# A change to a kernel

A Trainium2 kernel in Tile for eight cores. Each change is traced through the code before it is run; then its result is given, and at the end why.

## The inputs

From the reference program:

~~~python
kernel_name = 'mk_adj_resnorm_d4_adj_r2_fe804f'
~~~

The reference program's inputs, by name, type and shape, before any split over the cores:

~~~text
x: bfloat16 [4096, 128]
adj: bfloat16 [4096, 4096]
L0_gnn_W: bfloat16 [128, 128]
L0_gnn_b: bfloat16 [128]
L1_gnn_gat_W: bfloat16 [3, 128, 128]
L1_gnn_gat_a: bfloat16 [3, 256, 1]
L1_gnn_edge_Wih: bfloat16 [384, 128]
L1_gnn_edge_Whh: bfloat16 [384, 128]
L1_gnn_edge_bih: bfloat16 [384]
L1_gnn_edge_bhh: bfloat16 [384]
L1_gnn_node_Wih: bfloat16 [384, 128]
L1_gnn_node_Whh: bfloat16 [384, 128]
L1_gnn_node_bih: bfloat16 [384]
L1_gnn_node_bhh: bfloat16 [384]
L2_gnn_W: bfloat16 [128, 128]
L2_gnn_bias: bfloat16 [128]
L2_gnn_b: bfloat16 [1]
L3_gnn_evals: bfloat16 [4096]
L3_gnn_t: bfloat16 [1]
~~~

## The kernel

This version passes the check below. Parts that the changes do not touch are left out, as marked.

~~~python
import math
import concourse.bass as bass
import concourse.tile as tile
from concourse import mybir
from concourse.kernels.custom_comms import mesh
AF = mybir.ActivationFunctionType
ALU = mybir.AluOpType
AX = mybir.AxisListType
BF = mybir.dt.bfloat16
F32 = mybir.dt.float32
I32 = mybir.dt.int32
RG = [list(range(8))]
G = 32
DELTA = 136.0
SHIFT = 68.0
HEAD = 10.0
COVER = G * DELTA - HEAD - 2.0
EPS = 1e-5
def input_shard_spec():
    return {}
ENG = mybir.EngineType
class K:
# ... lines 23 to 29 stand in the diff
    va = k.small.tile([128, 2, n, 2], F32, tag="l_va", name="l_va")
    rs = k.small.tile([128, 2, n, 2], F32, tag="l_rs", name="l_rs")
    t = {}
    def stats(*qs):
        st = {}
        for q in qs:
            t[q] = make(q)
        for q in qs:
            st[q] = k.small.tile([128, 6], F32, tag="l_st", name="l_st")
            nc.vector.bn_stats(st[q][:], t[q])
        for q in qs:
            nc.vector.bn_aggr(mv[:, q, :], st[q][:])
    def power(i):
        v = mv[:, 2 * i:2 * i + 2, 1]
        nc.vector.tensor_scalar(va[:, i, 0, :], v, EPS, None, ALU.add)
        if extra:
            nc.vector.tensor_scalar(va[:, i, 1, :], v, extra, None, ALU.mult)
        nc.gpsimd.tensor_tensor(rs[:, i], va[:, i], k.mhalf[:, 0:2 * n].rearrange("p (a b) -> p a b", a=n), ALU.pow)
# ... lines 48 to 65 stand in the diff
    a = [k.psa.tile([128, 128], F32, tag="a", name=name) for _ in range(2)]
    b = k.psw.tile([128, 2, 512], F32, tag="w", name=name)
    return [a[0][:], a[1][:], b[:, 0, 0:128], b[:, 1, 0:128]]
def warm(k, rhs, n):
    t = k.psa.tile([128, 512], F32, tag="a", name="warm")
    for _ in range(n):
        k.nc.tensor.matmul(t[:], k.idn[:], rhs, start=True, stop=True)
def transpose_weights(k, dst, src, n, eng=None):
    nc = k.nc
    pt = k.psw.tile([128, n, 128], BF, tag="w", name="ptw")
    for i in range(n):
        nc.tensor.transpose(pt[:, i, :], src[:, i, :], k.idn[:])
# ... lines 78 to 81 left out
def plan_attention(chains):
    share = {"D": 0.31, "A": 0.41, "P": 0.28}
    acc = {"D": 0.3, "A": 0.1, "P": 0.0}
    how = []
    for u in range(48):
        for x in acc:
            acc[x] += share[x]
        if u >= 45:
            acc["P"] -= 1.0
        best = max(acc, key=acc.get)
        acc[best] -= 1.0
        how.append(best)
    lat, switch = 0.13, 0.11
    best = None
    for need in (1, 2, 3):
        for limit in (6, 8):
# ... lines 98 to 104 stand in the diff
                t = free["PE"]
                fs = sorted(slots)
                ready = [x for x in queue["num"] if x[0] <= t]
                nf = sum(s <= t for s in fs) if nxt < 48 and nxt - done < limit else 0
                if nf and (cfg == "sel" or nf >= need or not ready):
                    cand.append((t, 0, "PE", "sel", nxt))
                elif ready:
                    cand.append((t, 0, "PE", "num", min(ready)[1]))
                else:
                    if queue["num"]:
                        x = min(queue["num"])
                        cand.append((max(t, x[0]), 0, "PE", "num", x[1]))
# ... lines 117 to 125 left out
                t, _, e, kind, u = min(cand)
                if kind == "x":
                    _, d, fn = chains[u][pos[u]]
# ... lines 129 to 150 left out
                else:
# ... lines 152 to 154 left out
                    if kind != "copy":
                        queue["num"].append((t + d + lat, u, "num"))
                    else:
                        queue["DVE" if how[u] == "A" else "Pool"].append((t + d + lat, u, how[u]))
                    if kind in ("copy", "D"):
                        slots.append(t + d + lat)
            end = max(free.values())
            if best is None or end < best[0]:
                best = (end, need, limit, evs)
    evs = sorted(best[3], key=lambda x: x[0])
    ends = {}
    for _, kind, u in evs:
# ... lines 167 to 187 stand in the diff
        v = slice(256 * i, 256 * i + 256)
        n = T["n"]
        return v, T["r"][:, v], T["h"][:, v], T["z"][:, v], T["m"][:, v], n[:, v], T["pn"][:, 0, v]
    def m1(i):
        v, r, h, z, m, n, p = half(i)
        nc.vector.scalar_tensor_tensor(m, r, 1.0, h, ALU.add, ALU.mult)
    def m2(i):
        v, r, h, z, m, n, p = half(i)
        nc.vector.tensor_tensor(m, p, m, ALU.add)
# ... lines 197 to 199 left out
    def d1(i):
        v, r, h, z, m, n, p = half(i)
        if add is not None:
            nc.gpsimd.tensor_tensor(h, n, add[:, v], ALU.add)
        nc.vector.tensor_tensor(m, hT[:, v], n, ALU.subtract)
    def d2(i):
        v, r, h, z, m, n, p = half(i)
        nc.vector.scalar_tensor_tensor(m, z, 1.0, m, ALU.add, ALU.mult)
# ... lines 208 to 217 stand in the diff
        ("DVE", 0.34, lambda: m2(0)),
        ("DVE", 0.34, lambda: m2(1)),
        ("ACT", 0.4, lambda: n1(0)),
        ("ACT", 0.4, lambda: n1(1)),
    ]
    for f in (d1, d2, d3):
        steps += [("DVE", 0.34, lambda f=f: f(0)), ("DVE", 0.34, lambda f=f: f(1))]
    return steps
def make_h0(k, w0, xl, b0):
    nc = k.nc
    w0t = k.big.tile([128, 128], BF, name="w0t")
    transpose_weights(k, w0t[:], w0, 1)
    xlT = k.big.tile([128, 512], BF, name="xlT")
    transpose_weights(k, xlT[:], xl, 4, nc.scalar)
    h0 = k.big.tile([128, 4, 128], F32, tag="h0", name="h0")
    ph = k.psw.tile([128, 4, 128], F32, tag="w", name="ph")
    for q in range(4):
        nc.tensor.matmul(ph[:, q, :], xlT[:, q * 128:(q + 1) * 128], w0t[:], start=True, stop=True)
    nc.vector.tensor_tensor(h0[:], ph[:], b0[:].unsqueeze(1).to_broadcast([128, 4, 128]), ALU.add)
    return h0
# ... lines 238 to 249 left out
        k.tc, k.nc, k.big, k.work, k.small, k.psw, k.psa, k.ph = tc, nc, big, work, small, psw, psa, ph
        body(k, ins, outs[0])
def body(k, ins, out):
    tc, nc, big, work, small, psw, psa = k.tc, k.nc, k.big, k.work, k.small, k.psw, k.psa
    adj, x = ins["adj"], ins["x"]
    pid = nc.partition_id()
    idn = big.tile([128, 128], BF, name="idn")
    k.idn = idn
# ... lines 258 to 262 left out
    nidn = big.tile([128, 128], BF, name="nidn")
    nc.vector.tensor_scalar(nidn[:], idn[:], -1.0, 1.0, ALU.mult, ALU.add)
    k.nidn = nidn
# ... lines 266 to 276 left out
    step = big.tile([96, 3, 4, G], BF, name="step")
    stepb = big.tile([96, 3, 4, G], BF, name="stepb")
    step96 = big.tile([96, 96], BF, name="step96")
    hsel = big.tile([96, 3], F32, name="hsel")
    w0 = big.tile([128, 1, 128], BF, name="w0")
    nc.scalar.dma_start(out=w0[:, 0, :], in_=ins["L0_gnn_W"][:, :])
# ... lines 283 to 288 stand in the diff
    ars = []
    for j in range(8):
# ... lines 291 to 298 stand in the diff
        nc.sync.dma_start(out=t[:], in_=ins["L1_gnn_" + nm][:, :].rearrange("(g o) i -> o g i", g=3))
        wsrc[nm] = t
    gw = big.tile([128, 3, 128], BF, name="gw")
    nc.sync.dma_start(out=gw[:], in_=ins["L1_gnn_gat_W"][:, :, :].rearrange("h i o -> i h o"))
# ... lines 303 to 310 left out
    nc.sync.dma_start(out=b2[:], in_=ins["L2_gnn_bias"][:].unsqueeze(0).to_broadcast([128, 128]))
# ... lines 312 to 330 left out
    ra = big.tile([7, 4], F32, name="ra")
    rb = big.tile([7, 4], F32, name="rb")
    for t, b in ((ra, 0), (rb, 3)):
        nc.gpsimd.memset(t[:], 1.0)
        nc.gpsimd.affine_select(t[:], t[:], pattern=[[1, 4]], compare_op=ALU.is_equal, fill=0.0, base=b, channel_multiplier=-1)
    nc.vector.tensor_tensor(ra[:], ra[:], rb[:], ALU.add)
    lev = big.tile([128, 3, G], F32, name="lev")
    levi = big.tile([128, 3, G], I32, name="levi")
    nc.gpsimd.iota(levi[:], pattern=[[0, 3], [1, G]], base=0, channel_multiplier=0)
    nc.vector.tensor_scalar(lev[:], levi[:], -DELTA, HEAD, ALU.mult, ALU.add)
    i24 = big.tile([24, 12], BF, name="i24")
    i24b = big.tile([24, 12], BF, name="i24b")
    for t, b in ((i24, 0), (i24b, -12)):
        nc.gpsimd.memset(t[:], 1.0)
        nc.gpsimd.affine_select(t[:], t[:], pattern=[[-1, 12]], compare_op=ALU.is_equal, fill=0.0, base=b, channel_multiplier=1)
# ... lines 346 to 372 stand in the diff
        nc.vector.tensor_reduce(rs[:], prs[:], axis=AX.X, op=ALU.add)
        nc.vector.tensor_scalar(rs[:], rs[:], 1.0, 1e-30, ALU.add, ALU.max)
        rr = big.tile([128, 4], F32, name="rr")
# ... lines 376 to 387 stand in the diff
            transpose_weights(k, t[:], wsrc[nm], 3)
            wt[nm] = t
        w2t = big.tile([128, 128], BF, name="w2t")
        transpose_weights(k, w2t[:], w2, 1)
        gwT = big.tile([128, 384], BF, name="gwT")
        transpose_weights(k, gwT[:], gw, 3)
        pb = psa.tile([128, 12], BF, tag="a", name="pb")
        nc.tensor.transpose(pb[:], bb[:], idn[0:12, 0:12])
# ... lines 396 to 399 left out
        nc.vector.tensor_tensor(bhalf[:, :, 0:2], bTv[:, :, 0, 0:2], bTv[:, :, 1, 0:2], ALU.add)
        nc.vector.tensor_copy(bhalf[:, :, 2:3], bTv[:, :, 1, 2:3])
        nc.vector.tensor_scalar(bhalf[:], bhalf[:], 0.5, None, ALU.mult)
        gb = [{"r": bhalf[:, i, 0:1], "z": bhalf[:, i, 1:2], "hn": bhalf[:, i, 2:3], "in": bT[:, 6 * i + 2:6 * i + 3]} for i in range(2)]
        b8 = small.tile([128, 1], F32, name="b8")
# ... lines 405 to 410 stand in the diff
        uv = big.tile([128, 2, 3], F32, name="uv")
        nc.vector.tensor_copy(uv[:], pu[:].rearrange("p h s -> p s h"))
        for j in range(8):
            junk = k.ph.tile([128, 2, 512], BF, tag="junk", name="junk", bufs=2, offset=32768)
            for q in range(2):
                nc.scalar.activation(junk[:], ars[j][:, 2 * q:2 * q + 2, :], AF.Relu, scale=-1.0, accum_out=negp[:, 2 * j + q:2 * j + q + 1])
        dv = big.tile([128, 4], F32, name="dv")
        dj = big.tile([128, 4, 128], BF, name="dj")
        def own(t, q):
            return t[:, bass.ds(pid * 4 + q, 1), q * 128:(q + 1) * 128]
        for q in range(4):
            nc.vector.tensor_tensor(own(mk, q), own(mk, q), nidn[:].unsqueeze(1), ALU.mult)
# ... lines 423 to 425 left out
        x1b = big.tile([128, 4, 128], BF, name="x1b")
# ... lines 427 to 430 left out
        for part in (order[:16], order[16:]):
            for q in range(4):
                for c in part:
                    nc.tensor.matmul(pas[q], at[:, c, q * 128:(q + 1) * 128], yt(c), start=False, stop=(c == 31))
        x1T = big.tile([128, 512], F32, tag="x1T", name="x1T")
        x1Tb = big.tile([128, 512], BF, name="x1Tb")
        px = psw.tile([128, 512], F32, tag="w", name="px")
        pf = psw.tile([128, 4, 6], F32, tag="w", name="pf")
        def make(q):
            t = work.tile([128, 128], F32, tag="pre", name="pre", bufs=4)
            nc.vector.scalar_tensor_tensor(t[:], pas[q], rr[:, q:q + 1], xl[:, q, :], ALU.mult, ALU.add)
            return t[:]
# ... lines 443 to 459 stand in the diff
        ng = small.tile([128, 1], F32, name="ng")
        nc.vector.reduce_sum(ng[:], negp[:], axis=AX.X)
        eloc = big.tile([128, 4, 4], F32, name="eloc")
        nc.vector.tensor_scalar(eloc[:, :, 3], ng[:].to_broadcast([128, 4]), 0.0, 1e30, ALU.is_gt, ALU.mult)
        pe = psa.tile([128, 4, 2, 3], F32, tag="a", name="pe")
        for q in range(4):
            for c in range(32):
                nc.tensor.matmul(pe[:, q, :, :], mk[:, c, q * 128:(q + 1) * 128], ffv[:, c, :, 0:3], start=(c == 0), stop=(c == 31))
        es = small.tile([128, 4, 3], F32, name="es")
        es1 = small.tile([128, 4, 3], F32, name="es1")
        nc.vector.tensor_copy(es1[:], pe[:, :, 1, :])
        nc.vector.tensor_tensor(es[:], pe[:, :, 0, :], es1[:], ALU.add)
        nc.vector.scalar_tensor_tensor(eloc[:, :, 0:3], es[:], 0.2, es[:], ALU.mult, ALU.max)
        eg = big.tile([128, 8, 16], F32, name="eg")
        gather(tc, eg[:], eloc[:].rearrange("p q h -> p (q h)"))
        pns = psa.tile([128, 512], F32, tag="a", name="pns")
        def support(a, b):
            for i in range(a, b):
                c = order[i]
                nc.tensor.matmul(pns[:], x1t(c), at[:, c, :], start=(i == 0), stop=(i == 31))
        support(0, 12)
        ega = eg[:].rearrange("p k (q h) -> p (k q) h", q=4)
        egv = ega[:, :, 0:3]
        st7 = small.tile([128, 7], F32, name="st7")
        nc.vector.tensor_reduce(st7[:, 0:3], egv.rearrange("p c h -> p h c"), axis=AX.X, op=ALU.max)
        nc.vector.tensor_reduce(st7[:, 3:6], egv.rearrange("p c h -> p h c"), axis=AX.X, op=ALU.min, negate=True)
        nc.vector.tensor_reduce(st7[:, 6:7], ega[:, :, 3], axis=AX.X, op=ALU.max)
        p7 = psw.tile([7, 128], F32, tag="w", name="p7")
        nc.tensor.transpose(p7[:], st7[:], idf[:])
        support(12, 15)
        c7 = small.tile([7, 1], F32, name="c7")
        nc.vector.tensor_reduce(c7[:], p7[:], axis=AX.X, op=ALU.max)
        c7b = big.tile([7, 128], F32, name="c7b")
        nc.vector.tensor_copy(c7b[:], c7[:].to_broadcast([7, 128]))
        pT = psw.tile([128, 96], F32, tag="w", name="pT")
        nc.tensor.matmul(pT[:], c7b[:], sel7[:], start=True, stop=True)
        support(15, 32)
        T = big.tile([128, 3, G], F32, name="T")
        nc.vector.tensor_tensor(T[:], pT[:].rearrange("p (h g) -> p h g", h=3), lev[:], ALU.add)
        U = k.ph.tile([128, 32, 3, G], BF, name="U", offset=30720)
        U2 = k.ph.tile([128, 3, 32, G], BF, name="U2", offset=24576)
        UT = big.tile([128, 3, 8, 128], BF, name="UT")
# ... lines 502 to 508 stand in the diff
            for h in range(3):
# ... lines 510 to 539 stand in the diff
        for h in range(3):
            p = pot0[:] if h == 0 else pot[:, h - 1, :]
            nc.tensor.matmul(p, step[:, h, :, :].rearrange("p j g -> p (j g)"), Fl[:], start=True, stop=True)
        nc.vector.tensor_copy(OHT[:, 0, 0:256], pot0[:, 0:256])
        nc.scalar.copy(OHT[:, 0, 256:512], pot0[:, 256:512])
        nc.vector.tensor_copy(OHT[:, 1, :], pot[:, 0, :])
        nc.scalar.copy(OHT[:, 2, :], pot[:, 1, :])
        ac = big.tile([128, 32, 512], BF, tag="mkac", name="ac")
        acols = adj[:, bass.ds(pid * 512, 512)].rearrange("(k p q) c -> p k q c", p=128, q=4)
        for j in range(8):
            nc.sync.dma_start(out=ac[:, 4 * j:4 * j + 4, :], in_=acols[:, j, :, :])
        nrm = [big.tile([128, 512], BF, name=f"nrm{h}") for h in range(3)]
        OH1 = big.tile([96, 512], BF, name="OH1")
        ZO = big.tile([96, 512], F32, name="ZO")
        D = big.tile([128, 12], F32, name="D")
        rD = big.tile([128, 12], F32, name="rD")
        r24 = big.tile([128, 24], BF, name="r24")
# ... lines 557 to 562 stand in the diff
        nc.vector.tensor_tensor(ZO[:], z[:], OH1[:], ALU.mult)
        def x_pD():
            P["pD"] = psa.tile([128, 4, 3], F32, tag="a", name="pD")
            for q in range(4):
                nc.tensor.matmul(P["pD"][:, q, :], ZO[:, q * 128:(q + 1) * 128], hsel[:], start=True, stop=True)
        def x_D():
            nc.vector.tensor_scalar(D[:], P["pD"][:].rearrange("p q h -> p (q h)"), 1e-32, None, ALU.max)
            nc.vector.reciprocal(rD[:], D[:])
            nc.vector.scalar_tensor_tensor(rD[:], D[:], 1e-31, rD[:], ALU.is_gt, ALU.mult)
            nc.vector.tensor_copy(r24[:, 0:12], rD[:])
            nc.vector.tensor_tensor(r24[:, 12:24], rD[:], r24[:, 0:12], ALU.subtract)
        def x_prt():
            P["prt"] = psa.tile([24, 128], BF, tag="a", name="prt")
            nc.tensor.transpose(P["prt"][:], r24[:], idn[:])
        def x_prd(h):
            P["prd"] = psa.tile([128, 512], F32, tag="a", name="prd")
            for q in range(4):
                i = 3 * q + h
                nc.tensor.matmul(P["prd"][:, q * 128:(q + 1) * 128], i24[:, i:i + 1].to_broadcast([24, 128]), rDT[:], start=True, stop=True)
        norms = [
            ("PE", 0.6, x_pD),
            ("DVE", 0.6, x_D),
            ("PE", 0.1, x_prt),
            ("DVE", 0.1, lambda: nc.vector.tensor_copy(rDT[:], P["prt"][:])),
        ]
# ... lines 588 to 594 stand in the diff
            if kind == "x":
                u()
                continue
            h, m = divmod(u, 16)
            av = at[:, 2 * m:2 * m + 2, :]
            if kind == "sel":
                ess[u] = psw.tile([128, 2, 512], F32, tag="w", name="esel")
# ... lines 602 to 605 left out
            elif kind == "copy":
                ecs[u] = k.ph.tile([128, 2, 512], BF, tag="ec", name="ec", bufs=6, offset=20480)
                nc.scalar.copy(ecs[u][:], ess[u][:])
            elif kind == "num":
                first, last = ends[h]
                if u == first:
                    pnum[h] = psa.tile([128, 512], F32, tag="a", name="pnum")
                for i in range(2):
                    nc.tensor.matmul(pnum[h][:], x1t(2 * m + i), eas[u][:, i, :], start=(u == first and i == 0), stop=(u == last and i == 1))
                if u == last:
                    nc.vector.tensor_tensor(nrm[h][:], pnum[h][:], rdb[h][:], ALU.mult)
            else:
# ... lines 618 to 634 stand in the diff
        pxn = psa.tile([128, 512], BF, tag="a", name="pxn")
        xnT = big.tile([128, 512], BF, name="xnT")
        pg = psw.tile([128, 512], F32, tag="w", name="pg")
        for q in range(4):
            nc.tensor.transpose(pg[:, q * 128:(q + 1) * 128], no[:, q * 128:(q + 1) * 128], idf[:])
        def make(q):
            t = work.tile([128, 128], F32, tag="pre", name="pre", bufs=4)
            nc.vector.scalar_tensor_tensor(t[:], pg[:, q * 128:(q + 1) * 128], dv[:, q:q + 1], x1[:, q, :], ALU.mult, ALU.add)
            return t[:]
        late = []
        def emit(q, t, mean, rstd, rnorm):
            nc.vector.tensor_scalar(xn[:, q, :], t, mean, rnorm, ALU.subtract, ALU.mult)
            nc.tensor.transpose(pxn[:, q * 128:(q + 1) * 128], xn[:, q, :], idn[:])
# ... lines 648 to 654 stand in the diff
            fn()
            nc.scalar.copy(x2b[:, q, :], x2[:, q, :])
        x2g = big.tile([128, 8, 512], BF, tag="gA", name="x2g")
        gather(tc, x2g[:], x2b[:].rearrange("p q f -> p (q f)"))
        x2v = x2g[:].rearrange("p k (q f) -> p (k q) f", q=4)
        for q in range(4):
            nc.vector.tensor_tensor(own(at, q), own(at, q), dj[:, q, :].unsqueeze(1), ALU.add)
        x2p = big.tile([128, 4, 128], F32, name="x2p")
        nc.gpsimd.tensor_tensor(x2p[:], x2[:], b2[:].unsqueeze(1).to_broadcast([128, 4, 128]), ALU.add)
        coef = big.tile([128, 4], F32, name="coef")
        nc.scalar.activation(coef[:], ev[:], AF.Exp, scale=tef[:, 0:1])
        warm(k, xnT[:], 8)
# ... lines 667 to 692 left out
        po = psw.tile([128, 512], F32, tag="w", name="po")
        prd2 = psw.tile([128, 4], F32, tag="w", name="prd2")
        for i in range(2):
            v = slice(256 * i, 256 * i + 256)
            nc.vector.tensor_copy(pds[:, v], pd2[:, v])
# ... lines 698 to 703 stand in the diff
        x3 = big.tile([128, 4, 128], F32, name="x3")
        x3b = big.tile([128, 4, 128], BF, name="x3b")
        def make(q):
            t = work.tile([128, 128], F32, tag="pre", name="pre", bufs=4)
            nc.vector.scalar_tensor_tensor(t[:], po[:, q * 128:(q + 1) * 128], rd2[:, q:q + 1], x2p[:, q, :], ALU.mult, ALU.add)
            return t[:]
        late = []
# ... lines 711 to 718 stand in the diff
        acv = ac[:].rearrange("p c (r s) -> p c s r", s=4)
        warm(k, x3b[:].rearrange("p q f -> p (q f)"), 2)
        pss = four_banks(k, "ps")
        for part in (order[:16], order[16:]):
# ... lines 723 to 734 stand in the diff
        for part in (order[:16], order[16:]):
            for q in range(4):
                for c in part:
                    nc.tensor.matmul(pos[q], at[:, c, q * 128:(q + 1) * 128], wgt(c), start=(c == 0), stop=(c == 31))
        def make(q):
            t = work.tile([128, 128], F32, tag="pre", name="pre", bufs=4)
            nc.vector.tensor_tensor(t[:], pos[q], x3[:, q, :], ALU.add)
# ... lines 742 to 753 stand in the diff
    flag = nc.values_load(fli[0:1, 0:1], min_val=0, max_val=1)
    CH = 1024
    with tc.If(flag != 0), tc.tile_pool(name="slowd", bufs=1, space=bass.MemoryType.DRAM) as dp:
        fd = dp.tile([6, 4096], F32, name="fd")
        ed = dp.tile([6, 4096], F32, name="ed")
        fs = ph.tile([128, 6, 32], F32, name="s_fs", offset=0)
# ... lines 760 to 790 stand in the diff
                nm = ph.tile([128, 1], F32, tag="s_nm", name="s_nm", bufs=1, offset=8256)
                rd = ph.tile([128, 1], F32, tag="s_rd", name="s_rd", bufs=1, offset=8288)
                pr = k.psa.tile([128, 128], F32, tag="a", name="s_pr")
                for step in range(2):
                    for j in range(4):
                        a = ar[:, j * CH:(j + 1) * CH]
                        eb = ph.tile([128, 2, CH], F32, tag="s_eb", name="s_eb", bufs=1, offset=8320)
                        for i in range(2):
                            nc.sync.dma_start(out=eb[:, i, :], in_=ed[3 * i + h, j * CH:(j + 1) * CH].unsqueeze(0).to_broadcast([128, CH]))
                        s0 = ph.tile([128, CH], F32, tag="s_s0", name="s_s0", bufs=1, offset=16512)
                        nc.vector.scalar_tensor_tensor(s0[:], a, 0.0, eb[:, 0, :], ALU.is_gt, ALU.mult)
                        nc.vector.scalar_tensor_tensor(eb[:, 1, :], a, 0.0, eb[:, 1, :], ALU.is_lt, ALU.mult)
                        nc.vector.tensor_tensor(s0[:], s0[:], eb[:, 1, :], ALU.add)
                        nc.vector.tensor_scalar(eb[:, 0, :], a, 0.0, -9e15, ALU.is_equal, ALU.mult)
                        nc.vector.tensor_tensor(s0[:], s0[:], eb[:, 0, :], ALU.add)
                        if step == 0:
                            nc.vector.reduce_max(mx[:, j:j + 1], s0[:], axis=AX.X)
                            continue
                        nc.scalar.activation(s0[:], s0[:], AF.Exp, bias=nm[:, 0:1], accum_out=sm[:, j:j + 1])
                        w = ph.tile([128, CH], BF, tag="s_w", name="s_w", bufs=1, offset=20608)
                        nc.vector.tensor_tensor(w[:], s0[:], a, ALU.mult)
                        wv = w[:].rearrange("p (k c s) -> p k s c", c=128, s=4)
                        pt = k.psw.tile([128, 8, 128], BF, tag="w", name="s_pt")
                        for i in range(8):
                            nc.tensor.transpose(pt[:, i, :], wv[:, i // 4, i % 4, :], k.idn[:])
                        wT = ph.tile([128, 8, 128], BF, tag="s_wT", name="s_wT", bufs=1, offset=22656)
                        nc.vector.tensor_copy(wT[:], pt[:])
                        for i in range(8):
                            c = 8 * j + i
                            nc.tensor.matmul(pr[:], wT[:, i, :], x1t(c), start=(c == 0), stop=(c == 31))
                    if step == 0:
                        nc.vector.tensor_reduce(nm[:], mx[:], axis=AX.X, op=ALU.max, negate=True)
                nc.vector.reduce_sum(rd[:], sm[:], axis=AX.X)
                nc.vector.reciprocal(rd[:], rd[:])
                o = ph.tile([128, 128], BF, tag="s_o", name="s_o", bufs=1, offset=24704)
# ... lines 826 to 829 stand in the diff
~~~

## The check

Each version is built for the chip and then run in the instruction-level simulator with its race detector on. The run must end, and the outputs must be finite and agree with the reference within bounds. A version can fail by a data race, a semaphore race, a deadlock, NaN or inf, wrong values, a read of memory that it has not written, or a refusal by the build. The simulator fills memory that was never written with NaN and refuses most reads of bytes that still belong to an earlier tile. Tile gives a tile its slot at its first write; tiles of one tag take their slots in the order in which the code first writes them, while other ready work may be reordered; a deadlock over slots is found when the kernel is built. The race detector takes semaphore waits and drains, with what follows from them, as order. Queue order serves between TensorE's matmuls and transposes, except in the row-tile case below; on another engine it does not order a compute instruction's write after an earlier compute instruction's read, whatever the distance. It also counts as data races, when nothing orders them, two engines on one PSUM bank and 32-partition quadrant, reads included; two matmuls from different row tiles of one tiling mode into one bank and quadrant; and two Pool instructions in which different Q7 cores both read or both write the same 16 partitions, the cores being counted from each operand's start partition. A wait on an engine's compute instruction covers its earlier compute instructions. Most reads of SBUF or PSUM bytes last written under another tensor's name are refused, padding included.

## Change 1, to the kernel above

~~~diff
--- before.py
+++ after.py
@@ -23,7 +23,7 @@
     pass
 def gather(tc, out, inp, pat="R p f -> S p R f"):
     mesh.tile_mesh_allgather_device(tc, out, inp, pat, replica_groups=RG)
-def layernorm4(k, make, emit, extra=None):
+def layernorm4(k, make, emit, extra=None, together=False, sent=None):
     nc = k.nc
     n = 2 if extra else 1
     mv = k.small.tile([128, 4, 2], F32, tag="l_mv", name="l_mv")
@@ -48,18 +48,30 @@
     def out(*qs):
         for q in qs:
             emit(q, t[q], mv[:, q, 0:1], *[rs[:, q // 2, j, q % 2:q % 2 + 1] for j in range(n)])
+    sent = sent or (lambda i: None)
     stats(0, 1)
     power(0)
-    stats(2)
-    out(0, 1)
-    stats(3)
-    power(1)
+    if together:
+        stats(2, 3)
+        power(1)
+        out(0, 1)
+        sent(0)
+    else:
+        stats(2)
+        out(0, 1)
+        sent(0)
+        stats(3)
+        power(1)
     out(2, 3)
-def gather_halves(k, tag, src, name):
-    g = k.big.tile([128, 2, 8, 256], BF, tag=tag, name=name)
-    for i in range(2):
-        gather(k.tc, g[:, i], src[:, 2 * i:2 * i + 2, :].rearrange("p q f -> p (q f)"))
-    return lambda c: g[:, (c % 4) // 2, c // 4, (c % 2) * 128:(c % 2) * 128 + 128]
+    sent(1)
+class Halves:
+    def __init__(self, k, tag, src, name):
+        self.k, self.src = k, src
+        self.g = k.big.tile([128, 2, 8, 256], BF, tag=tag, name=name)
+    def send(self, i):
+        gather(self.k.tc, self.g[:, i], self.src[:, 2 * i:2 * i + 2, :].rearrange("p q f -> p (q f)"))
+    def __call__(self, c):
+        return self.g[:, (c % 4) // 2, c // 4, (c % 2) * 128:(c % 2) * 128 + 128]
 def half_order():
     return [4 * kk + q for half in range(2) for kk in range(8) for q in (2 * half, 2 * half + 1)]
 def four_banks(k, name):
@@ -98,7 +110,7 @@
             free = {"PE": 0.0, "ACT": 0.0, "DVE": 0.0, "Pool": 0.0}
             slots = [0.0] * 3
             queue = {"ACT": [], "DVE": [], "Pool": [], "num": []}
-            pos, at_ = [0] * len(chains), [0.0] * len(chains)
+            pos, at_ = [0] * len(chains), [2.2, 0.5]
             nxt, done, cfg, evs = 0, 0, "num", []
             while done < 48 or any(p < len(c) for p, c in zip(pos, chains)):
                 cand = []
@@ -167,21 +179,24 @@
         if kind == "num":
             ends[u // 16] = (ends.get(u // 16, (u, u))[0], u)
     return [e[1:] for e in evs], ends
-def gru(k, sT, hT, wih, whh, b, dst, add=None):
+def gru(k, parts, hT, whh, b, dst, add=None):
     nc, work = k.nc, k.work
     T = {}
-    def mm():
+    def mm_h():
         prz = T["prz"] = k.psw.tile([128, 2, 512], F32, tag="w", name="prz")
         pn = T["pn"] = k.psw.tile([128, 2, 512], F32, tag="w", name="pn")
         nc.tensor.matmul(pn[:, 1, :], whh[:, 256:384], hT, start=True, stop=True)
         for g in range(2):
             nc.tensor.matmul(prz[:, g, :], whh[:, g * 128:(g + 1) * 128], hT, start=True, stop=False)
-        for g in range(2):
-            nc.tensor.matmul(prz[:, g, :], wih[:, g * 128:(g + 1) * 128], sT, start=False, stop=True)
-        nc.tensor.matmul(pn[:, 0, :], wih[:, 256:384], sT, start=True, stop=True)
         for nm in ("h", "r", "z", "m", "n"):
             T[nm] = work.tile([128, 512], F32, tag="g_" + nm, name="g_" + nm, bufs=1)
         T["s"] = T["h"] if add is not None else T["n"]
+    def mm_i(i):
+        w, s = parts[i]
+        last = i == len(parts) - 1
+        for g in range(2):
+            nc.tensor.matmul(T["prz"][:, g, :], w[:, g * 128:(g + 1) * 128], s, start=False, stop=last)
+        nc.tensor.matmul(T["pn"][:, 0, :], w[:, 256:384], s, start=(i == 0), stop=last)
     def act(dst_, src, fn, bias, scale=1.0):
         return lambda: nc.scalar.activation(T[dst_][:], src(), fn, bias=bias, scale=scale)
     def half(i):
@@ -208,10 +223,10 @@
     def d3(i):
         v, r, h, z, m, n, p = half(i)
         nc.vector.scalar_tensor_tensor(dst[:, v], m, 0.5, T["s"][:, v], ALU.mult, ALU.add)
-    steps = [
-        ("PE", 2.1, mm),
+    steps = [("PE", 0.9, mm_h), ("ACT", 0.57, act("h", lambda: T["pn"][:, 1, :], AF.Identity, b["hn"], 0.5))]
+    steps += [("PE", 0.9, lambda i=i: mm_i(i)) for i in range(len(parts))]
+    steps += [
         ("ACT", 0.57, act("r", lambda: T["prz"][:, 0, :], AF.Tanh, b["r"], 0.5)),
-        ("ACT", 0.57, act("h", lambda: T["pn"][:, 1, :], AF.Identity, b["hn"], 0.5)),
         ("DVE", 0.34, lambda: m1(0)),
         ("DVE", 0.34, lambda: m1(1)),
         ("ACT", 0.57, act("z", lambda: T["prz"][:, 1, :], AF.Tanh, b["z"], 0.5)),
@@ -283,6 +298,7 @@
     b0 = big.tile([128, 128], BF, name="b0")
     nc.scalar.dma_start(out=b0[:], in_=ins["L0_gnn_b"][:].unsqueeze(0).to_broadcast([128, 128]))
     xl = big.tile([128, 4, 128], BF, name="xl")
+    nc.sync.dma_start(out=xl[:], in_=x[bass.ds(pid * 512, 512), :].rearrange("(p q) f -> p q f", q=4))
     at = big.tile([128, 32, 512], BF, name="at")
     negp = big.tile([128, 16], F32, name="negp")
     arows = adj[bass.ds(pid * 512, 512), :].rearrange("(p q) c -> p q c", q=4)
@@ -291,8 +307,6 @@
         ar = k.ph.tile([128, 4, 512], BF, tag="ar", name="ar", bufs=8, offset=0)
         nc.sync.dma_start(out=ar[:], in_=arows[:, :, j * 512:(j + 1) * 512])
         ars.append(ar)
-        if j == 1:
-            nc.sync.dma_start(out=xl[:], in_=x[bass.ds(pid * 512, 512), :].rearrange("(p q) f -> p q f", q=4))
     wsrc = {}
     for nm in ("edge_Wih", "edge_Whh", "node_Wih", "node_Whh"):
         t = big.tile([128, 3, 128], BF, name="s_" + nm)
@@ -346,27 +360,32 @@
     nc.vector.tensor_tensor(i24[:], i24[:], i24b[:], ALU.add)
     wz = big.tile([128, 512], BF, tag="Fl", name="wz")
     nc.vector.memset(wz[:], 0.0)
-    warm(k, wz[:], 9)
+    def ordered():
+        return tc.manual_schedule(engines={ENG.PE, ENG.DVE, ENG.Activation, ENG.Pool})
     prs = psa.tile([128, 4, 8], F32, tag="a", name="prs")
     mk = big.tile([128, 32, 512], BF, tag="mkac", name="mk")
-    for j in range(8):
-        ar = ars[j]
-        pt = psw.tile([128, 4, 512], BF, tag="w", name="pt")
-        arv = ar[:].rearrange("p q (c s) -> p q s c", s=4)
-        for s in range(4):
-            for q in range(4):
-                nc.tensor.transpose(pt[:, s, q * 128:(q + 1) * 128], arv[:, q, s, :], idn[:])
-        nc.vector.tensor_copy(at[:, 4 * j:4 * j + 2, :], pt[:, 0:2, :])
-        nc.scalar.copy(at[:, 4 * j + 2:4 * j + 4, :], pt[:, 2:4, :])
+    def sums(j):
         for q in range(4):
             for s in range(4):
                 nc.tensor.matmul(prs[:, q, j:j + 1], at[:, 4 * j + s, q * 128:(q + 1) * 128], onesb[:, 0:1], start=(s == 0), stop=(s == 3))
-        if j == 2:
-            h0 = make_h0(k, w0, xl, b0)
-    for j in range(16):
-        nc.vector.tensor_scalar(mk[:, 2 * j:2 * j + 2, :], at[:, 2 * j:2 * j + 2, :], 0.0, None, ALU.is_gt)
-    def ordered():
-        return tc.manual_schedule(engines={ENG.PE, ENG.DVE, ENG.Activation, ENG.Pool})
+        for i in (2 * j, 2 * j + 1):
+            nc.vector.tensor_scalar(mk[:, 2 * i:2 * i + 2, :], at[:, 2 * i:2 * i + 2, :], 0.0, None, ALU.is_gt)
+    with ordered():
+        warm(k, wz[:], 4)
+        h0 = make_h0(k, w0, xl, b0)
+        warm(k, wz[:], 3)
+        for j in range(8):
+            ar = ars[j]
+            pt = psw.tile([128, 4, 512], BF, tag="w", name="pt")
+            arv = ar[:].rearrange("p q (c s) -> p q s c", s=4)
+            for s in range(4):
+                for q in range(4):
+                    nc.tensor.transpose(pt[:, s, q * 128:(q + 1) * 128], arv[:, q, s, :], idn[:])
+            nc.vector.tensor_copy(at[:, 4 * j:4 * j + 2, :], pt[:, 0:2, :])
+            nc.scalar.copy(at[:, 4 * j + 2:4 * j + 4, :], pt[:, 2:4, :])
+            if j:
+                sums(j - 1)
+        sums(7)
     order = half_order()
     with ordered():
         rs = big.tile([128, 4], F32, name="rs")
@@ -376,12 +395,13 @@
         nc.gpsimd.tensor_tensor(rr[:], rs[:], mhalf[:], ALU.pow)
         nc.vector.scalar_tensor_tensor(rr[:], rs[:], 2e-30, rr[:], ALU.is_gt, ALU.mult)
         yl = big.tile([128, 4, 128], BF, name="yl")
-        for q in (0, 2, 1, 3):
-            if q < 2:
+        yt = Halves(k, "gA", yl, "yg")
+        for q in range(4):
+            if q % 2:
+                nc.scalar.mul(yl[:, q, :], h0[:, q, :], rr[:, q:q + 1])
+                yt.send(q // 2)
+            else:
                 nc.vector.tensor_scalar(yl[:, q, :], h0[:, q, :], rr[:, q:q + 1], None, ALU.mult)
-            else:
-                nc.scalar.mul(yl[:, q, :], h0[:, q, :], rr[:, q:q + 1])
-        yt = gather_halves(k, "gA", yl, "yg")
         wt = {}
         for nm in ("edge_Wih", "edge_Whh", "node_Wih", "node_Whh"):
             t = big.tile([128, 384], BF, name="t_" + nm)
@@ -405,6 +425,11 @@
         nc.vector.tensor_scalar(b8[:], sc2[:, 0:1], 0.125, None, ALU.mult)
         tef = small.tile([128, 1], F32, name="tef")
         nc.vector.tensor_scalar(tef[:], sc2[:, 1:2], 1e-8, -1.0, ALU.max, ALU.mult)
+        wg3 = [big.tile([128, 384], BF, name=f"wg{h}") for h in range(3)]
+        for h in range(3):
+            p = psw.tile([128, 384], F32, tag="w", name="pwg")
+            nc.tensor.matmul(p[:], gwT[:, h * 128:(h + 1) * 128], wt["node_Wih"][:], start=True, stop=True)
+            nc.vector.tensor_scalar(wg3[h][:], p[:], 1.0 / 3.0, None, ALU.mult)
         pu = psa.tile([128, 3, 2], F32, tag="a", name="pu")
         for h in range(3):
             nc.tensor.matmul(pu[:, h, :], gwT[:, h * 128:(h + 1) * 128], ga[:, h, :], start=True, stop=True)
@@ -443,17 +468,22 @@
         def emit(q, t, mean, rstd):
             nc.vector.tensor_scalar(x1[:, q, :], t, mean, rstd, ALU.subtract, ALU.mult)
             nc.tensor.transpose(px[:, q * 128:(q + 1) * 128], x1[:, q, :], idf[:])
-            nc.scalar.copy(x1T[:, q * 128:(q + 1) * 128], px[:, q * 128:(q + 1) * 128])
-            nc.tensor.matmul(pf[:, q, :], x1T[:, q * 128:(q + 1) * 128], uv[:].rearrange("p s h -> p (s h)"), start=True, stop=True)
             nc.gpsimd.tensor_copy(x1b[:, q, :], x1[:, q, :])
-        layernorm4(k, make, emit)
+        def sent(i):
+            v = slice(256 * i, 256 * i + 256)
+            nc.vector.tensor_copy(x1T[:, v], px[:, v])
+            for q in (2 * i, 2 * i + 1):
+                nc.tensor.matmul(pf[:, q, :], x1T[:, q * 128:(q + 1) * 128], uv[:].rearrange("p s h -> p (s h)"), start=True, stop=True)
+        layernorm4(k, make, emit, sent=sent)
         ff = big.tile([128, 4, 12], BF, name="ff")
         nc.vector.tensor_copy(ff[:, :, 0:6], pf[:])
         nc.vector.tensor_tensor(ff[:, :, 6:12], pf[:], ff[:, :, 0:6], ALU.subtract)
         ffg = big.tile([128, 8, 48], BF, name="ffg")
         gather(tc, ffg[:], ff[:].rearrange("p q f -> p (q f)"))
         ffv = ffg[:].rearrange("p k (q s u) -> p (k q) s u", q=4, s=2)
-        x1t = gather_halves(k, "gB", x1b, "x1g")
+        x1t = Halves(k, "gB", x1b, "x1g")
+        x1t.send(0)
+        x1t.send(1)
         nc.scalar.copy(x1Tb[:], x1T[:])
         for q in range(4):
             nc.vector.tensor_tensor(own(at, q), own(at, q), nidn[:].unsqueeze(1), ALU.mult)
@@ -502,7 +532,7 @@
         z = psa.tile([96, 512], F32, tag="a", name="z")
         nsT = big.tile([128, 512], BF, name="nsT")
         egr = big.tile([128, 512], F32, tag="h0", name="eo")
-        edge = gru(k, nsT[:], x1Tb[:], wt["edge_Wih"], wt["edge_Whh"], gb[0], egr[:])
+        edge = gru(k, [(wt["edge_Wih"], nsT[:])], x1Tb[:], wt["edge_Whh"], gb[0], egr[:])
         t4 = T[:].unsqueeze(1).to_broadcast([128, 4, 3, G])
         def put(m):
             p = psw.tile([128, 3, 128], BF, tag="w", name="put")
@@ -510,30 +540,30 @@
                 nc.tensor.transpose(p[:, h, :], U2[:, h, 4 * m:4 * m + 4, :].rearrange("p c g -> p (c g)"), idn[:])
             nc.scalar.copy(UT[:, :, m, :], p[:])
         for m in range(8):
-            ud = work.tile([128, 4, 3, G], F32, tag="ud", name="ud")
+            ud = work.tile([128, 4, 3, G], F32, tag="ud", name="ud", bufs=3)
             e4 = egv[:, 4 * m:4 * m + 4, :].unsqueeze(3).to_broadcast([128, 4, 3, G])
             nc.vector.tensor_tensor(ud[:], e4, t4, ALU.subtract)
             nc.vector.tensor_scalar(ud[:], ud[:], 0.0, None, ALU.min)
             nc.scalar.activation(U[:, 4 * m:4 * m + 4], ud[:], AF.Exp, bias=shiftc[:, 0:1])
             nc.gpsimd.tensor_copy(U2[:, :, 4 * m:4 * m + 4, :], U[:, 4 * m:4 * m + 4].rearrange("p c h g -> p h c g"))
+        nc.vector.tensor_copy(nsT[:], pns[:])
+        for m in range(8):
             for c in range(4 * m, 4 * m + 4):
                 nc.tensor.matmul(z[:], U[:, c].rearrange("p h g -> p (h g)"), mk[:, c, :], start=(c == 0), stop=(c == 31))
             if m == 1:
-                nc.vector.tensor_copy(nsT[:], pns[:])
-                pfl = psw.tile([1, 4], F32, tag="w", name="pfl")
-                nc.tensor.matmul(pfl[:], c7[:], ra[:], start=True, stop=True)
-                flf = small.tile([1, 1], F32, name="flf")
-                nc.vector.tensor_reduce(flf[:], pfl[:], axis=AX.X, op=ALU.max)
-                fli = big.tile([1, 1], I32, name="fli")
-                nc.vector.tensor_scalar(fli[:], flf[:], COVER, None, ALU.is_gt)
-            if m >= 2:
-                put(m - 2)
-                for _, _, fn in edge[3 * m - 6:3 * m - 3]:
-                    fn()
-        put(6)
-        put(7)
+                edge[0][2]()
+                edge[1][2]()
+            if m == 3:
+                for st in edge[2:7]:
+                    st[2]()
+            if m >= 4:
+                put(m - 4)
         Fl = big.tile([96, 512], BF, tag="Fl", name="Fl")
         nc.vector.tensor_scalar(Fl[:], z[:], 0.99 * math.exp(SHIFT), None, ALU.is_lt)
+        for m in range(4, 8):
+            put(m)
+        pfl = psw.tile([1, 4], F32, tag="w", name="pfl")
+        nc.tensor.matmul(pfl[:], c7[:], ra[:], start=True, stop=True)
         OHT = big.tile([128, 3, 512], BF, name="OHT")
         pot0 = psa.tile([128, 512], F32, tag="a", name="pot0")
         pot = psw.tile([128, 2, 512], F32, tag="w", name="pot")
@@ -557,6 +587,10 @@
         rDT = big.tile([24, 128], BF, name="rDT")
         rdb = [big.tile([128, 512], F32, name=f"rdb{h}") for h in range(3)]
         P = {}
+        flf = small.tile([1, 1], F32, name="flf")
+        nc.vector.tensor_reduce(flf[:], pfl[:], axis=AX.X, op=ALU.max)
+        fli = big.tile([1, 1], I32, name="fli")
+        nc.vector.tensor_scalar(fli[:], flf[:], COVER, None, ALU.is_gt)
         poh = psa.tile([96, 512], F32, tag="a", name="poh")
         nc.tensor.matmul(poh[:], step96[:], Fl[:], start=True, stop=True)
         nc.scalar.copy(OH1[:], poh[:])
@@ -588,7 +622,7 @@
         for h in range(3):
             norms.append(("PE", 0.3, lambda h=h: x_prd(h)))
             norms.append(("ACT", 0.48, lambda h=h: nc.scalar.copy(rdb[h][:], P["prd"][:])))
-        evs, ends = plan_attention([norms])
+        evs, ends = plan_attention([norms, edge[7:]])
         pnum, ess, ecs, eas = {}, {}, {}, {}
         pend = []
         for kind, u in evs:
@@ -618,17 +652,14 @@
                 eas[u] = k.ph.tile([128, 2, 512], BF, tag="ea", name="ea", bufs=10, offset=0)
                 eng = nc.gpsimd if kind == "P" else nc.vector
                 eng.tensor_tensor(eas[u][:], ess[u][:] if kind == "D" else ecs[u][:], av, ALU.mult)
+        no = big.tile([128, 512], F32, tag="x1T", name="no")
+        node = gru(k, [(wg3[h], nrm[h][:]) for h in range(3)], x1Tb[:], wt["node_Whh"], gb[1], no[:], egr[:])
+        node[0][2]()
+        node[1][2]()
     slow_path(k, ins, fli, x1t, ffv, nrm, pid)
     with ordered():
-        pes = psa.tile([128, 512], F32, tag="a", name="pes")
-        for h in range(3):
-            nc.tensor.matmul(pes[:], gw[:, h, :], nrm[h][:], start=(h == 0), stop=(h == 2))
-        esT = big.tile([128, 512], BF, name="esT")
-        nc.scalar.mul(esT[:, 0:256], pes[:, 0:256], 1.0 / 3.0)
-        nc.vector.tensor_scalar(esT[:, 256:512], pes[:, 256:512], 1.0 / 3.0, None, ALU.mult)
-        no = big.tile([128, 512], F32, tag="x1T", name="no")
-        for _, _, fn in gru(k, esT[:], x1Tb[:], wt["node_Wih"], wt["node_Whh"], gb[1], no[:], egr[:]):
-            fn()
+        for st in node[2:]:
+            st[2]()
         x2 = big.tile([128, 4, 128], F32, name="x2")
         x2b = big.tile([128, 4, 128], BF, name="x2b")
         xn = big.tile([128, 4, 128], BF, name="xn")
@@ -648,7 +679,7 @@
             late.append(lambda: nc.vector.tensor_scalar(x2[:, q, :], t, mean, rstd, ALU.subtract, ALU.mult))
             if q % 2:
                 nc.scalar.copy(xnT[:, q * 128 - 128:q * 128 + 128], pxn[:, q * 128 - 128:q * 128 + 128])
-        layernorm4(k, make, emit, 128.0)
+        layernorm4(k, make, emit, 128.0, together=True)
         xnTg = big.tile([128, 8, 512], BF, tag="gB", name="xnTg")
         gather(tc, xnTg[:], xnT[:])
         for q, fn in enumerate(late):
@@ -698,6 +729,7 @@
             nc.scalar.copy(n2[:, v], pn2[:, v])
         for q in range(4):
             nc.tensor.matmul(po[:, q * 128:(q + 1) * 128], n2[:, q * 128:(q + 1) * 128], w2t[:], start=True, stop=True)
+        for q in range(4):
             nc.tensor.matmul(prd2[:, q:q + 1], pds[:, q * 128:(q + 1) * 128], c32[:, 0:1], start=True, stop=True)
         rd2 = big.tile([128, 4], F32, name="rd2")
         nc.vector.reciprocal(rd2[:], prd2[:])
@@ -711,8 +743,8 @@
         def emit(q, t, mean, rstd):
             nc.vector.tensor_scalar(x3b[:, q, :], t, mean, rstd, ALU.subtract, ALU.mult)
             late.append(lambda: nc.vector.tensor_scalar(x3[:, q, :], t, mean, rstd, ALU.subtract, ALU.mult))
-        layernorm4(k, make, emit)
-        x3t = gather_halves(k, "gB", x3b, "x3g")
+        x3t = Halves(k, "gB", x3b, "x3g")
+        layernorm4(k, make, emit, together=True, sent=x3t.send)
         for fn in late:
             fn()
         wl = big.tile([128, 4, 128], BF, name="wl")
@@ -723,12 +755,13 @@
             for q in range(4):
                 for c in part:
                     nc.tensor.matmul(pss[q], acv[:, c, q, :], x3t(c), start=(c == 0), stop=(c == 31))
+        wgt = Halves(k, "gA", wl, "wg")
         for q in range(4):
             if q % 2:
                 nc.scalar.mul(wl[:, q, :], pss[q], coef[:, q:q + 1])
+                wgt.send(q // 2)
             else:
                 nc.vector.tensor_scalar(wl[:, q, :], pss[q], coef[:, q:q + 1], None, ALU.mult)
-        wgt = gather_halves(k, "gA", wl, "wg")
         warm(k, wl[:].rearrange("p q f -> p (q f)"), 2)
         x4 = big.tile([128, 4, 128], BF, name="x4")
         pos = four_banks(k, "po3")
@@ -742,12 +775,12 @@
             return t[:]
         def emit(q, t, mean, rstd):
             nc.vector.tensor_scalar(x4[:, q, :], t, mean, rstd, ALU.subtract, ALU.mult)
-        layernorm4(k, make, emit)
         og = big.tile([128, 2, 8, 256], BF, tag="gB", name="og")
         ov = out[:, :].rearrange("(k p h q) f -> p h k (q f)", p=128, h=2, q=2)
-        for i in range(2):
+        def sent(i):
             gather(tc, og[:, i], x4[:, 2 * i:2 * i + 2, :].rearrange("p q f -> p (q f)"))
             nc.sync.dma_start(out=ov[:, i], in_=og[:, i])
+        layernorm4(k, make, emit, sent=sent)
 def slow_path(k, ins, fli, x1t, ffv, nrm, pid):
     tc, nc, ph = k.tc, k.nc, k.ph
     adj = ins["adj"]
@@ -760,31 +793,34 @@
         nc.vector.tensor_tensor(fs[:], ffv[:, :, 0, :].rearrange("p c u -> p u c"), ffv[:, :, 1, :].rearrange("p c u -> p u c"), ALU.add)
         for s in range(6):
             nc.sync.dma_start(out=fd[s, :].rearrange("(k p q) -> p k q", p=128, q=4), in_=fs[:, s, :].rearrange("p (k q) -> p k q", q=4))
-        pos = ph.tile([128, 6, 32], F32, name="s_pos", offset=768)
-        neg = ph.tile([128, 6, 32], F32, name="s_neg", offset=1536)
+        pos = ph.tile([128, 6 * 32], F32, name="s_pos", offset=768)
+        neg = ph.tile([128, 6 * 32], F32, name="s_neg", offset=1536)
         rows = adj[:, :].rearrange("(p t) c -> p t c", t=32)
-        for s in range(6):
+        with tc.For_i(0, 6) as s:
             fb = ph.tile([128, 4096], F32, tag="s_fb", name="s_fb", bufs=1, offset=2304)
-            nc.sync.dma_start(out=fb[:], in_=fd[s, :].unsqueeze(0).to_broadcast([128, 4096]))
-            for t in range(32):
+            nc.sync.dma_start(out=fb[:], in_=fd[bass.ds(s, 1), :].to_broadcast([128, 4096]))
+            with tc.For_i(0, 32) as t:
                 ar = ph.tile([128, 4096], BF, tag="s_ar", name="s_ar", bufs=1, offset=18688)
-                nc.sync.dma_start(out=ar[:], in_=rows[:, t, :])
-                nc.gpsimd.affine_select(ar[:], ar[:], pattern=[[1, 4096]], compare_op=ALU.not_equal, fill=0.0, base=-t, channel_multiplier=-32)
+                nc.sync.dma_start(out=ar[:], in_=rows[:, bass.ds(t, 1), :].rearrange("p t c -> p (t c)"))
+                v = ar[:].rearrange("p (c t) -> p t c", t=32)[:, bass.ds(t, 1), :]
+                nc.vector.tensor_tensor(v, v, k.nidn[:].unsqueeze(1), ALU.mult)
                 for op, acc in ((ALU.is_gt, pos), (ALU.is_lt, neg)):
                     jk = ph.tile([128, 4096], BF, tag="s_jk", name="s_jk", bufs=1, offset=26880)
-                    nc.vector.scalar_tensor_tensor(jk[:], ar[:], 0.0, fb[:], op, ALU.mult, accum_out=acc[:, s, t:t + 1])
+                    nc.vector.scalar_tensor_tensor(jk[:], ar[:], 0.0, fb[:], op, ALU.mult, accum_out=acc[:, bass.ds(s * 32 + t, 1)])
+        pv = pos[:].rearrange("p (s t) -> p s t", t=32)
+        nv = neg[:].rearrange("p (s t) -> p s t", t=32)
         ee = ph.tile([128, 6, 32], F32, name="s_ee", offset=2304)
-        nc.vector.tensor_tensor(ee[:, 0:3, :], pos[:, 0:3, :], neg[:, 3:6, :], ALU.add)
-        nc.vector.tensor_tensor(ee[:, 3:6, :], neg[:, 0:3, :], pos[:, 3:6, :], ALU.add)
+        nc.vector.tensor_tensor(ee[:, 0:3, :], pv[:, 0:3, :], nv[:, 3:6, :], ALU.add)
+        nc.vector.tensor_tensor(ee[:, 3:6, :], nv[:, 0:3, :], pv[:, 3:6, :], ALU.add)
         nc.vector.scalar_tensor_tensor(ee[:], ee[:], 0.2, ee[:], ALU.mult, ALU.max)
         for s in range(6):
             nc.sync.dma_start(out=ed[s, :].rearrange("(p t) -> p t", t=32), in_=ee[:, s, :])
         own = adj[bass.ds(pid * 512, 512), :].rearrange("(p q) c -> p q c", q=4)
-        for q in range(4):
+        with tc.For_i(0, 4) as q:
             ar = ph.tile([128, 4096], BF, tag="s_ar2", name="s_ar2", bufs=1, offset=0)
-            nc.sync.dma_start(out=ar[:], in_=own[:, q, :])
-            v = ar[:].rearrange("p (k c s) -> p k s c", c=128, s=4)[:, bass.ds(pid, 1), q, :]
-            nc.vector.tensor_tensor(v, v, k.nidn[:].unsqueeze(1), ALU.mult)
+            nc.sync.dma_start(out=ar[:], in_=own[:, bass.ds(q, 1), :].rearrange("p q c -> p (q c)"))
+            v = ar[:].rearrange("p (k c s) -> p k s c", c=128, s=4)[:, bass.ds(pid, 1), bass.ds(q, 1), :]
+            nc.vector.tensor_tensor(v, v, k.nidn[:].unsqueeze(1).unsqueeze(1), ALU.mult)
             for h in range(3):
                 mx = ph.tile([128, 4], F32, tag="s_mx", name="s_mx", bufs=1, offset=8192)
                 sm = ph.tile([128, 4], F32, tag="s_sm", name="s_sm", bufs=1, offset=8224)
@@ -826,4 +862,4 @@
                 nc.vector.tensor_scalar(o[:], pr[:], rd[:, 0:1], None, ALU.mult)
                 pt = k.psw.tile([128, 128], BF, tag="w", name="s_po")
                 nc.tensor.transpose(pt[:], o[:], k.idn[:])
-                nc.vector.tensor_copy(nrm[h][:, q * 128:(q + 1) * 128], pt[:])
+                nc.vector.tensor_copy(nrm[h][:, bass.ds(q * 128, 128)], pt[:])
~~~

### Trace

1. Hunks in order.
- layernorm4 gains `together` and `sent`; tags l_st, l_mv, pre.
- Halves replaces gather_halves; tags gA, gB.
- plan_attention starts its two chains at 2.2 and 0.5.
- gru is split into mm_h and mm_i over `parts`; prz and pn of psw tag w.
- xl is loaded first.
- The transposes, row sums and mk move into one ordered block; prs of psa.
- yl is sent by halves; wg3 is added through pwg (psw).
- The x1T copy moves to DVE, in halves.
- ud gets bufs=3; the z loop is split from the U loop; the edge steps are spread; pfl moves behind the puts.
- flf and fli move; edge[7:] joins the plan.
- node mm_h goes ahead of slow_path, and pes and esT disappear.
- `together`/`sent` are used for x3, wl, out and partly xn; prd2 gets its own loop.
- slow_path gets dynamic loops.

2. layernorm4. With together=False and the default `sent`, the old order remains. With together=True, `stats(2, 3)` takes two l_st tiles, as `stats(0, 1)` did, so no greater depth is asked for. power(1) writes rs[:, 1] before out(2, 3) reads it, and out(0, 1) reads rs[:, 0] from power(0). The four t tiles fit `bufs=4`. This closes.

3. Halves indices. For c=0: half 0, k 0, columns 0:128. For c=14: half 1, k 3, columns 0:128. For c=31: half 1, k 7, columns 128:256. These equal the old lambda's. Does any send precede its data? yt.send(0) comes after q=1 and send(1) after q=3; wgt does the same; x3t.send(i) follows the emits for q=2i and 2i+1. Both writers of each half stand ahead of the gather in the code, so Tile has the read-after-write edges. The g tiles are created earlier, but a slot is taken at first write, which is the gather; the earlier users of gA and gB (x2g, xnTg, x3g) are read ahead of it in the code.

4. First ordered block. Slots in psa, whose count is left out: warm, warm, then prs; neither warm tile has a later reader, so prs gets a freed slot. Trip j=0: pt is transposed, and at 0:4 is copied by DVE and ACT. Trip j=1: at 4:8, then sums(0) reads at 0:4 and writes prs[:, q, 0] and mk 0:4. After j=7, sums(7) handles 28:32. Could one group's start damage another in prs? Each four-matmul group is finished before the next starts, and start clears bits rather than data, as the Trainium skill's PSUM page states. mk is covered by i = 0..15. h0 is made from xl, w0 and b0, whose DMAs do not depend on the block. Closed.

5. wg3. gwT holds [o, h*128+i], wt["node_Wih"] holds [o, gate]. `matmul(p, gwT_h, Wih)` gives [i, gate], 384 fp32 = 1536 bytes, one bank. It replaces pes followed by Wih: sum over h of nrm_h times gw_h, times 1/3, then Wih. Same algebra, and the 1/3 is in wg3. wt and gwT are both written just above. Closed on values, up to bf16 rounding.

6. x1T. `nc.vector.tensor_copy(x1T[:, v], px[:, v])` reads columns 0:256 while PE later transposes q=2,3 into the same bank of px. Is that a bank conflict? It is one tile, and Tile serialises same-bank accesses of two engines within a tensor. The pf matmuls read x1T after the copy. Closed.

7. gru steps. For edge, len(parts)=1: index 0 mm_h, 1 act h, 2 mm_i, 3 act r, 4 and 5 m1, 6 act z, 7 m2(0). The body runs 0 and 1 at m=1, 2 to 6 at m=3, the rest in the plan; none is skipped. nsT is copied from pns before the matmul loop, so mm_i has data. prz uses start=True in mm_h and start=False in mm_i; its two gates lie in separate 2 KiB banks. pn[:, 0] starts at i==0 and pn[:, 1] is another bank. For node, three parts: stop falls at i=2.

8. Slots of psw; `slots = [0.0] * 3` suggests three. At m=1 prz and pn take two; the puts begin at m=4, after act z frees prz. Then pn, the last puts, pfl and pot: with pn held, pfl and pot fill the others. pot is released by the OHT copies, pfl by flf; both are emitted before the first esel. Does pn, held into the attention, deadlock? sel 0 and sel 1 can use two slots; sel 2 waits for the first slot to be released, pn's being released by m2(1) on DVE. m2(0) is ready at 0.5 in the plan and m2(1) follows it. The DVE work that may precede m2(1) is multiplications of early units. x_D needs pD, whose chain begins at 2.2. So no DVE instruction ahead of m2(1) waits on a later PE one, as far as the printed planner shows (some lines are left out).

9. psa around z. pns is freed by nsT, z stays to ZO; pot0 takes the other, then poh after the OHT copies. pnum and the norm tiles follow as earlier. rdb[h] must be emitted ahead of nrm[h]; norms starting at 2.2 have about ten short steps, whereas a head has sixteen units, so the order holds by estimate.

10. fli is written from flf before values_load, and pfl reads c7 and ra, both long written. `no` shares tag x1T; x1T was last read by x1Tb's copy and pf. Node's h takes g_h with bufs=1, after edge's m1 has read the old one; egr is written by edge's d3 in the plan, before node's d1.

11. node across slow_path. prz and pn hold two of three psw slots; inside the If, s_pt and s_po each need one and are read soon after. s_pr is in psa. The third slot alternates, so no cycle. The partial sums of prz sit in banks that no other live tile holds, so the bits stay.

12. slow_path. Diagonal: row 32p+t, column 32c+t, equal when c=p; nidn [128,1,128] matches v [128,1,128]. For t=0, 15, 31 the accumulator column s*32+t runs to 191 at s=5, inside 192. For own, v is [128,1,1,128], matching the double unsqueeze. nrm columns q*128 end at 512. fd[ds(s,1), :] broadcasts over 128 partitions. Does `tc.For_i(0, 6)` without a step build? The builder's default is not shown; this is open.

13. Space. wg3 adds 2304 bytes per partition, ud perhaps 1536, and esT gives back 1024; the whole sum cannot be formed from the printed lines.

14. Weighing. No certain fault stands. Open points: dynamic loops within the If while node's PSUM tiles are live, and space. The riskiest new access is esel sharing the pool with pn, closed by m2(1)'s early place in edge[7:]. The forecast is a pass.

Verdict before the run: it passes the check (chance of passing: 72 in 100).

### Result

The version deadlocked.

~~~text
concourse.bass_interp.DeadlockException: Deadlock detected!
Tile s_pt_1885 (needed by I-1754, BassTileConditionalBlock from kernel.py::789) is waiting for a slot of tag 'w' of pool 'psw' (bufs=3); only 2 of that tag's slots are held (by pn_1729, prz_1728), but this control-flow block can't start until as many are free as its body uses.
If the tiles on a line above must be live at the same time, raise bufs= for their tag or give some of them another tag.
Core 0, ins I-2361, InstMatmult from kernel.py::198 deadlocked waiting for instruction I-2003, InstTensorCopy from kernel.py::865 to complete in instruction I-2361
Core 0, ins I-2362, InstMatmult from kernel.py::198 deadlocked waiting for instruction I-2003, InstTensorCopy from kernel.py::865 to complete in instruction I-2362
Core 0, ins I-2362, InstMatmult from kernel.py::198 deadlocked waiting for instruction I-2361, InstMatmult from kernel.py::198 to start in instruction I-2362
Core 0, ins I-2363, InstMatmult from kernel.py::199 deadlocked waiting for instruction I-2003, InstTensorCopy from kernel.py::865 to complete in instruction I-2363
Core 0, ins I-2363, InstMatmult from kernel.py::199 deadlocked waiting for instruction I-2362, InstMatmult from kernel.py::198 to start in instruction I-2363
Core 0, ins I-2364, InstMatmult from kernel.py::198 deadlocked waiting for instruction I-2362, InstMatmult from kernel.py::198 to start in instruction I-2364
Core 0, ins I-2364, InstMatmult from kernel.py::198 deadlocked waiting for instruction I-2363, InstMatmult from kernel.py::199 to start in instruction I-2364
Core 0, ins I-2365, InstMatmult from kernel.py::198 deadlocked waiting for instruction I-2180, InstTenso
~~~

## Trying a fix

The first lines of the message say that the conditional block cannot start: `s_pt` needs tag `w` of `psw`, bufs=3, while `prz` and `pn` hold two. The block needs as many slots free as its body uses before it starts. Its body has `s_pt` and `s_po` in `w`, so it asks for at least two and one is free. The change set this off with `node[0][2]()` and `node[1][2]()` ahead of `slow_path`: `prz` and `pn` are released only by `node[2:]` behind the block. The later lines, cut at the end, are matmuls waiting behind the block's copy. A repair must take the body's claim off `w`. Tag `a` of `psa` has no tile live across the block once `pnum` is read, so moving both tiles there keeps node's early start. No other printed tile of the block uses `w`.

~~~diff
--- before.py
+++ after.py
@@ -847,5 +847,5 @@
                         nc.vector.tensor_tensor(w[:], s0[:], a, ALU.mult)
                         wv = w[:].rearrange("p (k c s) -> p k s c", c=128, s=4)
-                        pt = k.psw.tile([128, 8, 128], BF, tag="w", name="s_pt")
+                        pt = k.psa.tile([128, 8, 128], BF, tag="a", name="s_pt")
                         for i in range(8):
                             nc.tensor.transpose(pt[:, i, :], wv[:, i // 4, i % 4, :], k.idn[:])
@@ -861,5 +861,5 @@
                 o = ph.tile([128, 128], BF, tag="s_o", name="s_o", bufs=1, offset=24704)
                 nc.vector.tensor_scalar(o[:], pr[:], rd[:, 0:1], None, ALU.mult)
-                pt = k.psw.tile([128, 128], BF, tag="w", name="s_po")
+                pt = k.psa.tile([128, 128], BF, tag="a", name="s_po")
                 nc.tensor.transpose(pt[:], o[:], k.idn[:])
                 nc.vector.tensor_copy(nrm[h][:, bass.ds(q * 128, 128)], pt[:])
~~~

The block then asks `psw` for nothing. In `psa`, `s_pr` holds one slot and `s_pt`, later `s_po`, use the other in turn; `four_banks` shows at least two slots. `s_pt` is 2048 bytes, the size of the other `a` tiles, so no bank is added. The remaining risk is a fault that the deadlock hid, in the dynamic loops or the accumulation kept across the block. Chance of passing: 77 in 100.

The patched version passed the check.

The pass confirms that freeing the block of tag `w` suffices; the patched version was not run on a chip. It cures the fault and keeps `mm_h` early. "A repair must take the body's claim off `w`" is too strong: moving `node[0]` and `node[1]` behind `slow_path` would also free the slots, at the cost of that start. "the size of the other `a` tiles" is false: `s_pr` has 512 bytes per partition. Nothing printed shows whether `flag` was set in the run, so the pass shows that the block builds and can be ordered, not that its values are right.

## Why change 1 failed

The message gives the deciding rule for this block: it can't start until as many slots of tag `w` are free as its body uses. The block cannot wait for node's tiles either, because node's `mm_i` matmuls read `nrm[h][:]`, which the block writes. Before the change the whole node `gru` ran after `slow_path`, so neither of its `psw` tiles was live across the block.

On a chip. The build stops while the instructions are being ordered, so no program exists and nothing reaches a chip.

The trace in hindsight. Step 11 went wrong. It counted correctly that "prz and pn hold two of three psw slots", then closed with "The third slot alternates, so no cycle". That assumed that the If needs only one slot free at a time. The same step had both kinds of `w` tile of the body in view, and step 5's sum over nrm_h shows what node's remaining matmuls read, but the dependency on the block's last line was not followed.

Step 14 named esel beside pn as the riskiest access; the block was. It did list the If with node's PSUM tiles live as an open point, but named no fault there. Step 12 left `tc.For_i(0, 6)` open; the patched version builds with that call unchanged. Step 1 also lists `wl` among the uses of `together` and `sent`; no `layernorm4` call sends `wl`, whose halves go out through direct calls of `wgt.send`. That slip played no part in the fault.

To carry over. When a change keeps PSUM tiles live across a Tile `If`, compare the free slots of their tag with all the slots that the block's body asks for, counted together, and check whether the instructions that release those tiles depend on what the block writes.
